# A change to a kernel

A Trainium2 kernel in Tile. Each change is traced through the code before it is run; then its result is given, and at the end why.

## The inputs

From the reference program:

~~~python
kernel_name = 'mk_sandwich_d1_jaxref_r4_c457a6'
~~~

The reference program's inputs, by name, type and shape:

~~~text
L0_attn_x: float32 [1, 4096, 256]
L0_attn_w_attn: float32 [768, 256]
L0_attn_b_attn: float32 [768]
L0_attn_la_attn: float32 [32, 256]
L0_attn_lb_attn: float32 [768, 32]
L0_attn_w_proj: float32 [256, 256]
L0_attn_b_proj: float32 [256]
L0_attn_la_proj: float32 [32, 256]
L0_attn_lb_proj: float32 [256, 32]
L0_ffn_qweights: int32 [6, 256, 256]
L0_ffn_scales: float32 [6, 256, 16]
L0_ffn_biases: float32 [6, 256]
L0_ffn_lora_a: float32 [6, 32, 256]
L0_ffn_lora_b: float32 [6, 256, 32]
L0_ffn_ln_gamma: float32 [3, 256]
L0_ffn_ln_beta: float32 [3, 256]
~~~

## The kernel

This version passes the check below.

~~~python
from contextlib import ExitStack
from itertools import chain
import concourse.bass as bass
import concourse.tile as tile
from concourse import mybir
from concourse._compat import with_exitstack
from concourse.bass import ds, ts
from concourse.masks import make_identity
F32 = mybir.dt.float32
I32 = mybir.dt.int32
F32R = mybir.dt.float32r
AF = mybir.ActivationFunctionType
ALU = mybir.AluOpType
AX = mybir.AxisListType
PSUM = bass.MemoryType.PSUM
DRAM = bass.MemoryType.DRAM
P = 128
NEG = -3.0e38
EPS = 1e-5
LEAD = 6
ORDER = (
    "1010451027632103021012342016023107234120431023750340511327470715263445610463206271753523"
    "640572046752142556701463746522157315674523603146543657363745465766775467"
)
@with_exitstack
def tile_layer(
    ctx: ExitStack,
    tc: tile.TileContext,
    x: bass.AP,
    w_attn_t: bass.AP,
    b_attn: bass.AP,
    la_attn: bass.AP,
    lb_attn_t: bass.AP,
    w_proj_t: bass.AP,
    b_proj: bass.AP,
    la_proj: bass.AP,
    lb_proj_t: bass.AP,
    qweights: bass.AP,
    scales: bass.AP,
    biases: bass.AP,
    lora_a: bass.AP,
    lora_b_t: bass.AP,
    ln_gamma: bass.AP,
    ln_beta: bass.AP,
    out: bass.AP,
):
    nc = tc.nc
    T, C = x.shape
    H, HD, R = 16, 16, 32
    G = H // 4
    CH = 512
    NT = CH // P
    NCH = T // CH
    NC = C // P
    NB = ln_gamma.shape[0]
    GS = C // scales.shape[2]
    VW = HD + 1
    LORA_SCALE = 0.5
    SM_SCALE = 1.0 / 4.0
    const = ctx.enter_context(tc.tile_pool(name="const", bufs=1))
    small = ctx.enter_context(tc.tile_pool(name="small", bufs=3))
    dram = ctx.enter_context(tc.tile_pool(name="dram", bufs=1, space=DRAM))
    first = ctx.enter_context(ExitStack())
    def until_phase_two(name, **where):
        return first.enter_context(tc.tile_pool(name=name, reuse_waits="tile", **where))
    prepared = until_phase_two("prepared", bufs=2)
    work = until_phase_two("work", bufs=2)
    kv = until_phase_two("kv", bufs=1)
    stacks = until_phase_two("stacks", bufs=2)
    ps_m = until_phase_two("ps_m", bufs=3, space=PSUM)
    ps_sc = until_phase_two("ps_sc", bufs=2, space=PSUM)
    ps_av = until_phase_two("ps_av", bufs=1, space=PSUM)
    def misc(name="misc"):
        return ps_m.tile([P, 512], F32, tag="one", name=name)
    def stage(shape, dtype=F32):
        return work.tile(shape, dtype, tag="stage", name="stage", bufs=3)
    ident = const.tile([P, P], F32, name="ident")
    make_identity(nc, ident)
    mask = const.tile([P, CH], F32, name="mask")
    nc.gpsimd.memset(mask, 0.0)
    nc.gpsimd.affine_select(
        out=mask[:, ds(CH - P, P)],
        in_=mask[:, ds(CH - P, P)],
        pattern=[[-1, P]],
        compare_op=ALU.is_ge,
        fill=NEG,
        base=0,
        channel_multiplier=1,
    )
    neg_half = const.tile([P, NT], F32, name="neg_half")
    nc.gpsimd.memset(neg_half, -0.5)
    maxima = [const.tile([P, NT, 2, HD * 4], F32, name=f"maxima{i}") for i in range(2)]
    for t in maxima:
        nc.gpsimd.memset(t, 0.0)
    ones = const.tile([P, 2, P], F32R, name="ones")
    xs = {}
    def load_x(ch):
        xs[ch] = prepared.tile([P, NT, C], F32, tag="x", name="x_sb")
        nc.sync.dma_start(xs[ch], x[ts(ch, CH), :].rearrange("(t p) c -> p t c", p=P))
    load_x(0)
    la_a = work.tile([R, 2, C], F32, tag="y", name="la_a", bufs=2)
    lb_a = prepared.tile([R, 4 * C], F32, tag="tok", name="lb_a")
    w_qkv = const.tile([P, NC, 3 * C], F32, name="w_qkv")
    w_p = const.tile([P, NC, C], F32, name="w_p")
    raws = [stage([P, NC, C]) for _ in range(4)]
    def load_weight(i, queue):
        src = w_proj_t if i == 3 else w_attn_t[:, ts(i, C)]
        queue.dma_start(raws[i], src.rearrange("(c p) o -> p c o", p=P))
    def fold(i, cs=range(NC)):
        for c in cs:
            ps = misc()[:, :C]
            nc.tensor.matmul(
                ps,
                lhsT=la_a[:, i // 3, ts(c, P)],
                rhs=lb_a[:, ts(i, C)],
                start=True,
                stop=True,
            )
            dst = w_p[:, c, :] if i == 3 else w_qkv[:, c, ts(i, C)]
            nc.vector.tensor_tensor(dst, ps, raws[i][:, c, :], ALU.add)
    nc.scalar.dma_start(la_a[:, 0, :], la_attn)
    nc.scalar.dma_start(lb_a[:, 0 : 3 * C], lb_attn_t)
    load_weight(0, nc.scalar)
    load_weight(1, nc.scalar)
    b_row = work.tile([1, 2 * C], F32, tag="o", name="b_row", bufs=2)
    nc.sync.dma_start(b_row, b_attn[0 : 2 * C].rearrange("(a o) -> a o", a=1))
    load_weight(2, nc.sync)
    load_x(1)
    nc.vector.tensor_scalar(la_a[:, 0, :], la_a[:, 0, :], LORA_SCALE, None, ALU.mult)
    where = const.tile([P, 2], F32, name="where")
    b_all = const.tile([P, 8], F32, name="b_all")
    b_qk, b_stack = b_all[:, :4], b_all[:, 4:]
    is_low = const.tile([P, 2], F32, name="is_low")
    b_low = const.tile([P, 4], F32, name="b_low")
    w_stack = work.tile([P, NC, 2, 2 * P], F32, tag="p", name="w_stack", bufs=5)
    b_four = work.tile([1, 4 * P], F32, tag="o", name="b_four", bufs=2)
    def four_times(engine, dst, src):
        engine.tensor_copy(
            dst.rearrange("p (h r d) -> p h r d", r=4, d=HD),
            src.rearrange("p (h r d) -> p h r d", r=1, d=HD).to_broadcast(
                [dst.shape[0], 4, 4, HD]
            ),
        )
    def stack_weights(i):
        for c in range(NC):
            four_times(nc.gpsimd, w_stack[:, c, i, :], w_qkv[:, c, ds(i * C, 4 * HD)])
    def small_constants():
        for i in range(2):
            four_times(nc.vector, b_four[:, ts(i, 2 * P)], b_row[:, ds(i * C, 4 * HD)])
        ps = misc()
        for i in range(4):
            nc.tensor.matmul(
                ps[:, i : i + 1],
                lhsT=b_row[:, ts(i, P)],
                rhs=ident[0:1, 0:1],
                start=True,
                stop=True,
            )
            nc.tensor.matmul(
                ps[:, 4 + i : 5 + i],
                lhsT=b_four[:, ts(i, P)],
                rhs=ident[0:1, 0:1],
                start=True,
                stop=True,
            )
        nc.vector.tensor_copy(b_all, ps[:, :8])
        rows = ident.rearrange("p (i m n d) -> p i m n d", m=2, n=2, d=HD)
        nc.vector.tensor_reduce(is_low[:, 0:1], rows[:, :, 1], AX.XYZ, ALU.add)
        nc.vector.tensor_reduce(is_low[:, 1:2], rows[:, :, :, 1], AX.XYZ, ALU.add)
        nc.vector.tensor_tensor(
            b_low.rearrange("p (i q) -> p i q", q=2),
            b_stack.rearrange("p (i q) -> p i q", q=2),
            is_low.rearrange("p (i q) -> p i q", q=1).to_broadcast([P, 2, 2]),
            ALU.mult,
        )
        picks = ident.rearrange("p (i q) -> p i q", i=2)
        for p in range(2):
            nc.vector.tensor_reduce(
                where[:, p : p + 1], picks[:, :, ds(2 * p, 2)], AX.XY, ALU.add
            )
        nc.vector.tensor_copy(
            ones, where.rearrange("p (a b) -> p a b", b=1).to_broadcast([P, 2, P])
        )
    b_p = const.tile([P, 1, C], F32, name="b_p")
    b_f1 = const.tile([P, NB, C], F32, name="b_f1")
    f_vecs = const.tile([P, NC, 3 * NB], F32, name="f_vecs")
    def for_phase_two():
        nc.sync.dma_start(la_a[:, 1, :], la_proj)
        nc.sync.dma_start(lb_a[:, 3 * C :], lb_proj_t)
        load_weight(3, nc.sync)
        nc.sync.dma_start(b_p[:, 0, :], b_proj.partition_broadcast(P))
        b_v = small.tile([P, NC, 1], F32, tag="b_v", name="b_v", bufs=1)
        nc.sync.dma_start(b_v[:, :, 0], b_attn[ds(2 * C, C)].rearrange("(c p) -> p c", p=P))
        for b in range(NB):
            nc.sync.dma_start(b_f1[:, b, :], biases[2 * b].partition_broadcast(P))
        f_rows = const.tile([3 * NB, C], F32, name="f_rows")
        nc.sync.dma_start(f_rows[0:NB, :], ln_gamma)
        nc.sync.dma_start(f_rows[NB : 2 * NB, :], ln_beta)
        for b in range(NB):
            nc.sync.dma_start(
                f_rows[2 * NB + b : 2 * NB + b + 1, :], biases[2 * b + 1 : 2 * b + 2, :]
            )
        yield
        nc.vector.tensor_scalar(la_a[:, 1, :], la_a[:, 1, :], LORA_SCALE, None, ALU.mult)
        for c in range(NC):
            fold(3, [c])
            yield
        rows = work.tile([P, NC, P], F32, tag="o", name="rows", bufs=2)
        nc.vector.tensor_copy(rows, b_v.to_broadcast([P, NC, P]))
        ps = misc()[:, :C]
        for c in range(NC):
            nc.tensor.matmul(
                ps, lhsT=rows[:, c, :], rhs=w_p[:, c, :], start=c == 0, stop=c == NC - 1
            )
        nc.vector.tensor_tensor(b_p[:, 0, :], b_p[:, 0, :], ps, ALU.add)
        yield
        ps = misc()
        for c in range(NC):
            nc.tensor.transpose(
                ps[:, ts(c, 3 * NB)], f_rows[:, ts(c, P)], ident[: 3 * NB, : 3 * NB]
            )
        nc.vector.tensor_copy(f_vecs.rearrange("p c n -> p (c n)"), ps[:, : NC * 3 * NB])
        yield
    w_f = [const.tile([P, NC, C], F32, name=f"w_f{i}") for i in range(2 * NB)]
    def ffn_weight(i):
        raw = stage([P, NC, C], I32)
        nc.sync.dma_start(raw, qweights[i].rearrange("(c p) d -> p c d", p=P))
        sc = small.tile([P, NC * C // GS, 1], F32, tag="sc", name="sc", bufs=2)
        for c in range(NC):
            n = C // GS
            nc.sync.dma_start(sc[:, ts(c, n), 0], scales[i, ts(c, P), :])
        lab = work.tile([R, 2, C], F32, tag="y", name="lab", bufs=2)
        nc.sync.dma_start(lab[:, 0, :], lora_a[i])
        nc.sync.dma_start(lab[:, 1, :], lora_b_t[i])
        yield
        w = stage([P, NC * C // GS, GS])
        nc.gpsimd.tensor_scalar(
            w.rearrange("p g e -> p (g e)"),
            raw.rearrange("p c d -> p (c d)"),
            1.0 / 7.5,
            -1.0,
            ALU.mult,
            ALU.add,
        )
        nc.gpsimd.tensor_tensor(w, w, sc.to_broadcast([P, NC * C // GS, GS]), ALU.mult)
        wv = w.rearrange("p (c g) e -> p c (g e)", c=NC)
        yield
        for c in range(NC):
            ps = misc()[:, :C]
            nc.tensor.matmul(
                ps, lhsT=lab[:, 0, ts(c, P)], rhs=lab[:, 1, :], start=True, stop=False
            )
            for o in range(NC):
                nc.tensor.matmul(
                    ps[:, ts(o, P)],
                    lhsT=wv[:, o, ts(c, P)],
                    rhs=ident,
                    start=False,
                    stop=o == NC - 1,
                )
            nc.scalar.copy(w_f[i][:, c, :], ps)
            yield
    def row_stats(mv, src, tiles=range(NT)):
        for t in tiles:
            st = small.tile([P, 6], F32, tag="st", name="st", bufs=4)
            nc.vector.bn_stats(st, src[:, t, :])
            nc.vector.bn_aggr(mv[:, t, :], st)
    def row_scales(mv, rstd, shift):
        nc.gpsimd.tensor_scalar(shift, mv[:, :, 1], EPS, None, ALU.add)
        nc.gpsimd.tensor_tensor(rstd, shift, neg_half, ALU.pow)
        nc.gpsimd.tensor_tensor(shift, mv[:, :, 0], rstd, ALU.mult)
        nc.gpsimd.tensor_scalar(shift, shift, -1.0, None, ALU.mult)
    def scaled(dst, src, rstd, shift, tiles=range(NT)):
        for t in tiles:
            nc.scalar.activation(
                dst[:, t, :],
                src[:, t, :],
                AF.Identity,
                bias=shift[:, t : t + 1],
                scale=rstd[:, t : t + 1],
            )
    def to_features(src, c):
        ps = misc()
        for t in range(NT):
            nc.tensor.transpose(ps[:, ts(t, P)], src[:, t, ts(c, P)], ident)
        return ps
    def tok():
        return prepared.tile([P, NT, C], F32, tag="tok", name="tok")
    vs, ys = {}, {}
    kds, qds, qss, kss = {}, {}, {}, {}
    def project(xnT, f, i, dst):
        halves = [
            prepared.tile([P, CH], F32R, tag=f"half{n}", name=f"half{n}", bufs=3) for n in range(2)
        ]
        ps = misc()
        for c in range(NC):
            nc.tensor.matmul(
                ps,
                lhsT=w_qkv[:, c, ds(i * C + f * P, P)],
                rhs=xnT[:, c, :],
                start=c == 0,
                stop=c == NC - 1,
            )
        bias = b_qk[:, 2 * i + f : 2 * i + f + 1]
        nc.scalar.activation(halves[0], ps, AF.Identity, bias=bias, scale=1.0)
        nc.vector.scalar_tensor_tensor(
            halves[1],
            ps,
            bias,
            halves[0].bitcast(F32),
            ALU.add,
            ALU.subtract,
        )
        rows = dst.rearrange("(h r d) t -> r h d t", r=4, d=HD)[:, ds(f * P // HD, P // HD)]
        for r in range(4):
            half = halves[r % 2 if i else r // 2]
            nc.sync.dma_start(rows[r].bitcast(F32), half.bitcast(F32))
    def stack(xnT, i, pair, t):
        ps = misc()
        for c in range(NC):
            nc.tensor.matmul(
                ps,
                lhsT=w_stack[:, c, i, ts(pair, P)],
                rhs=xnT[:, c, :],
                start=c == 0,
                stop=c == NC - 1,
            )
        dst = t[:, pair, :]
        at = 2 * i + pair
        nc.scalar.activation(
            dst, ps, AF.Identity, bias=b_low[:, at : at + 1], scale=is_low[:, i : i + 1]
        )
        nc.vector.scalar_tensor_tensor(
            dst,
            ps,
            b_stack[:, at : at + 1],
            dst.bitcast(F32),
            ALU.add,
            ALU.subtract,
        )
    def fetch(tag, src, g, bufs):
        t = stacks.tile([P, 2, CH], F32R, tag=tag, name=tag, bufs=bufs)
        nc.sync.dma_start(
            t.bitcast(F32), src.rearrange("(g p r) t -> g r p t", g=G, p=2)[g].bitcast(F32)
        )
        return t
    def prep(ch):
        mv = small.tile([P, NT, 2], F32, tag="mv", name="mv")
        rstd, shift = (small.tile([P, NT], F32, tag=n, name=n) for n in ("rstd", "shift"))
        pieces = [range(0, NT, 2), range(1, NT, 2)]
        for tiles in pieces:
            row_stats(mv, xs[ch], tiles)
            yield
        row_scales(mv, rstd, shift)
        xn = tok()
        for tiles in pieces:
            scaled(xn, xs[ch], rstd, shift, tiles)
            yield
        if ch and ch + 1 < NCH:
            load_x(ch + 1)
        xnT = prepared.tile([P, NC, CH], F32, tag="xnT", name="xnT")
        for c in range(NC):
            nc.scalar.copy(xnT[:, c, :], to_features(xn, c))
            yield
        qds[ch] = dram.tile([4 * C, CH], F32R, tag="qd", name="qd", bufs=3)
        kds[ch] = dram.tile([4 * C, CH], F32R, name=f"kd{ch}")
        vs[ch] = kv.tile([P, NT, H * VW + HD], F32, name=f"v{ch}")
        for f in range(NC):
            for i in range(2):
                project(xnT, f, i, (qds, kds)[i][ch])
                yield
            if ch == f == 0:
                qss[0, 0], k0 = (
                    stacks.tile([P, 2, CH], F32R, tag=tag, name=tag, bufs=bufs)
                    for tag, bufs in (("qs", 3), ("ks", 11))
                )
                kss[0, 0] = {0: k0}
                qss[0, 1], kss[0, 1] = fetch("qs", qds[0], 1, 3), {0: fetch("ks", kds[0], 1, 11)}
                for pair in range(2):
                    for i in range(2):
                        stack(xnT, i, pair, k0 if i else qss[0, 0])
                        yield
        v = vs[ch]
        heads = v[:, :, : H * VW].rearrange("p t (h e) -> p t h e", e=VW)
        nc.gpsimd.memset(heads[:, :, :, HD : HD + 1], 1.0)
        nc.gpsimd.memset(v[:, :, H * VW :], 0.0)
        for t0 in range(0, NT, 2):
            ps = misc().rearrange("p (t o) -> p t o", t=2)
            for i in range(2):
                for c in range(NC):
                    nc.tensor.matmul(
                        ps[:, i, :],
                        lhsT=xnT[:, c, ts(t0 + i, P)],
                        rhs=w_qkv[:, c, 2 * C :],
                        start=c == 0,
                        stop=c == NC - 1,
                    )
            nc.scalar.copy(
                heads[:, t0 : t0 + 2, :, 0:HD], ps.rearrange("p t (h d) -> p t h d", d=HD)
            )
            yield
    mss = {}
    groups = [(ch, g) for ch in range(NCH) for g in range(G)]
    def stacks_of(ch, g, kc):
        if (ch, g) not in qss:
            qss[ch, g], kss[ch, g] = fetch("qs", qds[ch], g, 3), {}
        if kc not in kss[ch, g]:
            kss[ch, g][kc] = fetch("ks", kds[kc], g, 11)
    def maxima_of(ch, g):
        stacks_of(ch, g, ch)
        qs, ks = qss[ch, g], kss[ch, g]
        parts = small.tile([P, NT, 4, NCH], F32, tag="parts", name="parts", bufs=2)
        order = [ch, *range(ch)]
        for kc, following in zip(order, [*order[1:], None]):
            stacks_of(ch, g, kc)
            if following is not None:
                stacks_of(ch, g, following)
            elif (ch, g) != groups[-1]:
                n = ch * G + g + 1
                stacks_of(*groups[n], groups[n][0])
            uses = [[(t, pair, 0, CH)] for t in range(NT) for pair in range(2)]
            if kc == ch:
                uses = [[(3, pair, 0, CH)] for pair in range(2)]
                uses += [[(2, pair, 0, 3 * P), (0, pair, 3 * P, P)] for pair in range(2)]
                uses += [[(1, pair, 2 * P * pair, 2 * P) for pair in range(2)]]
            for use in uses:
                pss = [misc("sc_max") for _ in range(2)]
                for t, pair, at, w in use:
                    for i in range(2):
                        rows = ds(64 * i, 64)
                        nc.tensor.matmul(
                            pss[i][:, ds(at, w)],
                            lhsT=qs[rows, pair, ts(t, P)],
                            rhs=ks[kc][rows, pair, :w],
                            start=True,
                            stop=True,
                        )
                for i, ps in enumerate(pss):
                    for t, pair, at, w in use:
                        part = parts[:, t, 2 * pair + i, kc : kc + 1]
                        if kc < ch:
                            nc.vector.tensor_reduce(part, ps, AX.X, ALU.max)
                            continue
                        masked = small.tile([P, CH], F32, tag="masked", name="masked", bufs=1)
                        nc.vector.tensor_tensor_reduce(
                            out=masked[:, :w],
                            in0=ps[:, ds(at, w)],
                            in1=mask[:, CH - w :],
                            scale=1.0,
                            scalar=NEG,
                            op0=ALU.add,
                            op1=ALU.max,
                            accum_out=part,
                        )
                if kc != max(ch - 1, 0) or use is not uses[-1]:
                    yield
        top = small.tile([P, NT, 4], F32, tag="top", name="top", bufs=2)
        nc.vector.tensor_reduce(
            top.rearrange("p t j -> p (t j)"),
            parts.rearrange("p t j k -> p (t j) k")[:, :, : ch + 1],
            AX.X,
            ALU.max,
            negate=True,
        )
        m = maxima[(ch * G + g) % 2]
        high, low = (m[:, :, :, ds(n, 2, 2)].rearrange("p t i q -> p t q i") for n in range(2))
        top = top.rearrange("p t (q i) -> p t q i", i=2)
        nc.vector.tensor_copy(high.bitcast(F32R), top)
        nc.vector.tensor_tensor(low, top, high, ALU.subtract)
        yield
    def spread_maxima(ch, g):
        m = maxima[(ch * G + g) % 2]
        ps = misc()
        for t in range(NT):
            nc.tensor.transpose(
                ps[:, ts(t, P)], m[:, t, :, :].rearrange("p i e -> p (i e)"), ident
            )
        ms = work.tile([P, CH], F32R, tag="ms", name="ms", bufs=2)
        nc.scalar.copy(ms, ps)
        mss[ch, g] = ms
    avs, outs, yds = {}, {}, {}
    def uses_of(ch):
        own = NT * ch
        uses = [[(own, pair, 0)] for pair in range(2)]
        uses += [[(own + 1, pair, 0), (own + 3, pair, 3 * P)] for pair in range(2)]
        uses += [[(own + 2, pair, 2 * P * pair) for pair in range(2)]]
        return uses + [[(kt, pair, 0)] for kt in range(own) for pair in range(2)]
    def pieces_of(ch):
        own = NT * ch
        return [[own], [own + 1, own + 3], [own + 2], *([kt] for kt in range(own))]
    def first_query(ch, kt):
        return max(0, kt - NT * ch) * P
    found = {}
    def scores(ch, g, use):
        qs, ks, ms = qss[ch, g], kss[ch, g], mss[ch, g]
        ps = ps_sc.tile([P, 2, 512], F32, tag="sc", name="sc_exp")
        for kt, pair, at in use:
            c0 = first_query(ch, kt)
            for i in range(2):
                rows = ds(64 * i, 64)
                nc.tensor.matmul(
                    ps[:, i, ds(at, CH - c0)],
                    lhsT=ks[kt // NT][rows, pair, ts(kt % NT, P)],
                    rhs=qs[rows, pair, c0:],
                    start=True,
                    stop=False,
                )
            for i in range(2):
                rows = ds(64 * i, 64)
                nc.tensor.matmul(
                    ps[:, i, ds(at, CH - c0)],
                    lhsT=ones[rows, pair, :],
                    rhs=ms[rows, c0:],
                    start=False,
                    stop=True,
                )
        pr = work.tile([P, 2, CH], F32, tag="p", name="probs", bufs=5)
        nc.scalar.activation(pr, ps, AF.Exp, scale=SM_SCALE)
        for kt, pair, at in use:
            if kt >= NT * ch:
                nc.gpsimd.affine_select(
                    out=pr[:, :, ds(at, P)],
                    in_=pr[:, :, ds(at, P)],
                    pattern=[[0, 2], [1, P]],
                    compare_op=ALU.is_ge,
                    fill=0.0,
                    base=0,
                    channel_multiplier=-1,
                )
            found[ch, g, kt, pair] = pr, at - first_query(ch, kt)
    def values(ch, g, piece):
        pieces = pieces_of(ch)
        if piece == 0:
            avs[ch, g] = ps_av.tile([P, CH], F32, tag="av", name="av")
        av = avs[ch, g]
        for kt in pieces[piece]:
            c0 = first_query(ch, kt)
            for j in range(4):
                pr, shift = found[ch, g, kt, j // 2]
                nc.tensor.matmul(
                    av[ts(j, 32), c0:],
                    lhsT=vs[kt // NT][:, kt % NT, ds((4 * g + j) * VW, 32)],
                    rhs=pr[:, j % 2, c0 + shift : CH + shift],
                    start=piece == 0,
                    stop=piece == len(pieces) - 1,
                )
        if piece == len(pieces) - 1:
            o = outs[ch, g] = work.tile([P, CH], F32, tag="o", name="o", bufs=2)
            nc.scalar.copy(o, avs.pop((ch, g)))
    def finish(ch, g):
        o = outs.pop((ch, g))
        ps = misc()
        for t in range(NT):
            nc.tensor.transpose(ps[:, ts(t, P)], o[:, ts(t, P)], ident)
        rows = ps.rearrange("p (t j e) -> p t j e", t=NT, e=32)
        rden = small.tile([P, NT, 4, 1], F32, tag="rden", name="rden", bufs=2)
        nc.vector.reciprocal(rden, rows[:, :, :, HD : HD + 1])
        if g == 0:
            ys[ch] = work.tile([P, NT, C], F32, tag="y", name="y", bufs=2)
        nc.vector.tensor_tensor(
            ys[ch][:, :, ts(g, 4 * HD)].rearrange("p t (j d) -> p t j d", d=HD),
            rows[:, :, :, 0:HD],
            rden.to_broadcast([P, NT, 4, HD]),
            ALU.mult,
        )
        if g == G - 1:
            yds[ch] = dram.tile([P, NT, C], F32, name=f"yd{ch}")
            nc.sync.dma_start(yds[ch], ys.pop(ch))
    def tail(ch, kept, work, psum):
        def banks():
            return psum.tile([P, 2, 512], F32, tag="ps", name="ps")
        def tok():
            return work.tile([P, NT, C], F32, tag="u", name="u", bufs=10)
        def features(src):
            ps = banks()
            for c in range(NC):
                for t in range(NT):
                    nc.tensor.transpose(ps[:, c, ts(t, P)], src[:, t, ts(c, P)], ident)
            return ps
        def linear(srcT, w):
            ps = banks().rearrange("p b (t o) -> p (b t) o", t=2)
            for t in range(NT):
                for c in range(NC):
                    nc.tensor.matmul(
                        ps[:, t, :],
                        lhsT=srcT[:, c, ts(t, P)],
                        rhs=w[:, c, :],
                        start=c == 0,
                        stop=c == NC - 1,
                    )
            return ps
        def norm_of(src, shift="shift"):
            mv = kept.tile([P, NT, 2], F32, tag="mv", name="mv")
            rstd, shift = (
                kept.tile([P, NT], F32, tag=name, name=name) for name in ("rstd", shift)
            )
            row_stats(mv, src)
            row_scales(mv, rstd, shift)
            return rstd, shift
        y = work.tile([P, NT, C], F32, tag="y", name="y", bufs=NCH)
        (nc.gpsimd if ch < NCH - 1 else nc.sync).dma_start(y, yds[ch])
        xt = kept.tile([P, NT, C], F32, tag="xt", name="xt")
        nc.sync.dma_start(xt, x[ts(ch, CH), :].rearrange("(t p) c -> p t c", p=P))
        yield
        yT = work.tile([P, NC, CH], F32, tag="fm", name="fm", bufs=7)
        nc.scalar.copy(yT, features(y))
        yield
        a = tok()
        nc.vector.tensor_tensor(a, linear(yT, w_p), b_p.to_broadcast([P, NT, C]), ALU.add)
        rstd, shift_a = norm_of(a, "shift_a")
        yield
        for t in range(NT):
            nc.vector.scalar_tensor_tensor(
                xt[:, t, :], a[:, t, :], rstd[:, t : t + 1], xt[:, t, :], ALU.mult, ALU.add
            )
        rstd, shift = norm_of(xt)
        yield
        h = tok()
        scaled(h, xt, rstd, shift)
        yield
        hT = kept.tile([P, NC, CH], F32, tag="hT", name="hT")
        nc.scalar.copy(hT, features(h))
        yield
        for b in range(NB):
            u = tok()
            nc.vector.tensor_tensor(
                u,
                linear(hT, w_f[2 * b]),
                b_f1[:, b : b + 1, :].to_broadcast([P, NT, C]),
                ALU.add,
            )
            rstd, shift = norm_of(u)
            yield
            scaled(u, u, rstd, shift)
            yield
            gT = work.tile([P, NC, CH], F32, tag="fm", name="fm", bufs=7)
            ps = features(u)
            for c in range(NC):
                nc.scalar.activation(
                    gT[:, c, :],
                    ps[:, c, :],
                    AF.Gelu,
                    bias=f_vecs[:, c, NB + b : NB + b + 1],
                    scale=f_vecs[:, c, b : b + 1],
                )
            yield
            ps = banks()
            for o in range(NC):
                for c in range(NC):
                    nc.tensor.matmul(
                        ps[:, o, :],
                        lhsT=w_f[2 * b + 1][:, c, ts(o, P)],
                        rhs=gT[:, c, :],
                        start=c == 0,
                        stop=c == NC - 1,
                    )
            for o in range(NC):
                nc.vector.scalar_tensor_tensor(
                    hT[:, o, :],
                    ps[:, o, :],
                    f_vecs[:, o, 2 * NB + b : 2 * NB + b + 1],
                    hT[:, o, :],
                    ALU.add,
                    ALU.add,
                )
            yield
        ps = banks().rearrange("p b (t c) -> p (b t) c", t=2)
        for t in range(NT):
            for c in range(NC):
                nc.tensor.transpose(ps[:, t, ts(c, P)], hT[:, c, ts(t, P)], ident)
        rstd, shift = norm_of(ps)
        nc.gpsimd.tensor_tensor(shift, shift, shift_a, ALU.add)
        yield
        z = tok()
        scaled(z, ps, rstd, shift)
        yield
        nc.vector.tensor_tensor(z, z, xt, ALU.add)
        nc.sync.dma_start(out[ts(ch, CH), :].rearrange("(t p) c -> p t c", p=P), z)
    def run(steps):
        for _ in steps:
            pass
    def steps_of(steps, count):
        for _ in range(count):
            next(steps, None)
    begin = [0]
    for ch, _ in groups:
        begin.append(begin[-1] + len(uses_of(ch)))
    dues = []
    for n, (ch, g) in enumerate(groups):
        since, until = (
            max(0, begin[i] - (LEAD if i > G else LEAD // 2)) if i >= 0 else 0 for i in (n - 1, n)
        )
        steps = len(uses_of(ch))
        dues += [since + i * (until - since) // steps for i in range(steps)]
    stream = chain.from_iterable(maxima_of(*group) for group in groups)
    computing = ("PE", "DVE", "Activation", "Pool")
    computing = {getattr(mybir.EngineType, e) for e in computing}
    with tc.manual_schedule(engines=computing):
        made = 0
        def maxima_until(use):
            nonlocal made
            while made < len(dues) and dues[made] <= use:
                next(stream)
                made += 1
        own, following, late = prep(0), prep(1), for_phase_two()
        small_constants()
        steps_of(own, 2)
        for i in range(2):
            fold(i)
        steps_of(own, 2)
        for i in range(2):
            stack_weights(i)
        steps_of(own, 2)
        steps_of(following, 2)
        steps_of(own, 1)
        steps_of(following, 1)
        steps_of(own, 1)
        steps_of(following, 1)
        steps_of(own, 4)
        for i, _ in enumerate(uses_of(0)):
            next(stream)
            made += 1
            if i:
                steps_of(own, 1)
            else:
                fold(2)
        steps_of(late, 1)
        spread_maxima(0, 0)
        others, count, done, until = iter(()), 0, 0, 1
        def others_of(ch):
            others, count, until = iter(()), 0, (G - 1) * len(uses_of(ch)) - 2 * LEAD
            if ch == 0:
                others, count, until = chain(following, late), 12, G * len(uses_of(ch))
            if ch + 2 < NCH:
                others, count = chain(others, prep(ch + 2)), count + 12
            if ch < 2 * NB:
                weights = ffn_weight(ch)
                if ch:
                    next(weights)
                others, count = chain(others, weights), count + (3 if ch else 4)
            return others, count, until
        every = [(n, i) for n, group in enumerate(groups) for i in range(len(uses_of(group[0])))]
        behind = []
        for turn in range(0, len(every), 2):
            ready = len(behind)
            for n, i in every[turn : turn + 2]:
                ch, g = groups[n]
                uses = uses_of(ch)
                scores(ch, g, uses[i])
                for piece, kts in enumerate(pieces_of(ch)):
                    last = max(j for j, use in enumerate(uses) if any(k[0] in kts for k in use))
                    if last == i:
                        behind.append((ch, g, piece))
            maxima_until(turn)
            for piece in behind[:ready]:
                values(*piece)
            del behind[:ready]
            maxima_until(turn + 1)
            for n, i in every[turn : turn + 2]:
                ch, g = groups[n]
                size = len(uses_of(ch))
                if g == i == 0:
                    others, count, until = others_of(ch)
                    done = 0
                if i == max(3, size - 4) and n + 1 < len(groups):
                    spread_maxima(*groups[n + 1])
                if i == 3 and n:
                    finish(*groups[n - 1])
                if i != 3 and i != size - 4:
                    now = count * min(g * size + i + 1, until) // until - done
                    done += now
                    for _ in range(now):
                        next(others, None)
        for piece in behind:
            values(*piece)
        finish(*groups[-1])
    first.close()
    def of_phase_two(name, **where):
        return ctx.enter_context(tc.tile_pool(name=name, reuse_waits="tile", **where))
    work = of_phase_two("turned", bufs=4)
    kept = of_phase_two("kept", bufs=NCH)
    psum = of_phase_two("ps", bufs=4, space=PSUM)
    steps = [tail(ch, kept, work, psum) for ch in range(NCH)]
    run(next(s) for s in steps)
    with tc.manual_schedule(engines=computing):
        for ch in ORDER:
            next(steps[int(ch)], None)
_SHAPE = (1, 4096, 256)
def kernel(**inputs):
    import concourse.bacc as bacc
    import numpy as np
    from concourse.bass_utils import run_bass_kernel_spmd
    a = {k.split("_", 2)[2]: np.asarray(v) for k, v in inputs.items()}
    given = {
        "x": a["x"].reshape(_SHAPE[1:]),
        "w_attn_t": a["w_attn"].T,
        "b_attn": a["b_attn"],
        "la_attn": a["la_attn"],
        "lb_attn_t": a["lb_attn"].T,
        "w_proj_t": a["w_proj"].T,
        "b_proj": a["b_proj"],
        "la_proj": a["la_proj"],
        "lb_proj_t": a["lb_proj"].T,
        "qweights": a["qweights"],
        "scales": a["scales"],
        "biases": a["biases"],
        "lora_a": a["lora_a"],
        "lora_b_t": a["lora_b"].transpose(0, 2, 1),
        "ln_gamma": a["ln_gamma"],
        "ln_beta": a["ln_beta"],
    }
    nc = bacc.Bacc("TRN2", target_bir_lowering=False, num_devices=1)
    arrays, args = {}, []
    for name, v in given.items():
        v = np.ascontiguousarray(v)
        arrays[f"in_{name}_dram"] = v
        args.append(
            nc.dram_tensor(
                f"in_{name}_dram", v.shape, mybir.dt.from_np(v.dtype), kind="ExternalInput"
            ).ap()
        )
    args.append(nc.dram_tensor("out_dram", _SHAPE[1:], F32, kind="ExternalOutput").ap())
    with tile.TileContext(nc) as tc:
        tile_layer(tc, *args)
    r = run_bass_kernel_spmd(nc, [arrays], core_ids=[0])
    return r.results[0]["out_dram"].reshape(_SHAPE)
~~~

## The check

Each version is built for the chip and then run in the instruction-level simulator with its race detector on. The run must end, and the outputs must be finite and agree with the reference within bounds. A version can fail by a data race, a semaphore race, a deadlock, NaN or inf, wrong values, a read of memory that it has not written, or a refusal by the build. The simulator fills memory that was never written with NaN and refuses most reads of bytes that still belong to an earlier tile. Tile gives a tile its slot at its first write; tiles of one tag take their slots in the order in which the code first writes them, while other ready work may be reordered; a deadlock over slots is found when the kernel is built.

## Change 1, to the kernel above

~~~diff
--- before.py
+++ after.py
@@ -491,29 +491,31 @@
     def first_query(ch, kt):
         return max(0, kt - NT * ch) * P
     found = {}
-    def scores(ch, g, use):
+    def open_use(ch, g, use):
+        return ch, g, use, ps_sc.tile([P, 2, 512], F32, tag="sc", name="sc_exp")
+    def scores(opened, i):
+        ch, g, use, ps = opened
         qs, ks, ms = qss[ch, g], kss[ch, g], mss[ch, g]
-        ps = ps_sc.tile([P, 2, 512], F32, tag="sc", name="sc_exp")
+        rows = ds(64 * i, 64)
         for kt, pair, at in use:
             c0 = first_query(ch, kt)
-            for i in range(2):
-                rows = ds(64 * i, 64)
-                nc.tensor.matmul(
-                    ps[:, i, ds(at, CH - c0)],
-                    lhsT=ks[kt // NT][rows, pair, ts(kt % NT, P)],
-                    rhs=qs[rows, pair, c0:],
-                    start=True,
-                    stop=False,
-                )
-            for i in range(2):
-                rows = ds(64 * i, 64)
-                nc.tensor.matmul(
-                    ps[:, i, ds(at, CH - c0)],
-                    lhsT=ones[rows, pair, :],
-                    rhs=ms[rows, c0:],
-                    start=False,
-                    stop=True,
-                )
+            columns = ds(at, CH - c0)
+            nc.tensor.matmul(
+                ps[:, i, columns],
+                lhsT=ks[kt // NT][rows, pair, ts(kt % NT, P)],
+                rhs=qs[rows, pair, c0:],
+                start=True,
+                stop=False,
+            )
+            nc.tensor.matmul(
+                ps[:, i, columns],
+                lhsT=ones[rows, pair, :],
+                rhs=ms[rows, c0:],
+                start=False,
+                stop=True,
+            )
+    def close_use(opened):
+        ch, g, use, ps = opened
         pr = work.tile([P, 2, CH], F32, tag="p", name="probs", bufs=5)
         nc.scalar.activation(pr, ps, AF.Exp, scale=SM_SCALE)
         for kt, pair, at in use:
@@ -528,23 +530,37 @@
                     channel_multiplier=-1,
                 )
             found[ch, g, kt, pair] = pr, at - first_query(ch, kt)
-    def values(ch, g, piece):
+    last_values = None
+    def values(ch, g, piece, half):
+        nonlocal last_values
         pieces = pieces_of(ch)
-        if piece == 0:
+        begins, ends = piece == half == 0, half == 1 and piece == len(pieces) - 1
+        if begins:
             avs[ch, g] = ps_av.tile([P, CH], F32, tag="av", name="av")
         av = avs[ch, g]
+        rows = ds(64 * half, 64)
         for kt in pieces[piece]:
             c0 = first_query(ch, kt)
             for j in range(4):
                 pr, shift = found[ch, g, kt, j // 2]
-                nc.tensor.matmul(
+                made = nc.tensor.matmul(
                     av[ts(j, 32), c0:],
-                    lhsT=vs[kt // NT][:, kt % NT, ds((4 * g + j) * VW, 32)],
-                    rhs=pr[:, j % 2, c0 + shift : CH + shift],
-                    start=piece == 0,
-                    stop=piece == len(pieces) - 1,
+                    lhsT=vs[kt // NT][rows, kt % NT, ds((4 * g + j) * VW, 32)],
+                    rhs=pr[rows, j % 2, c0 + shift : CH + shift],
+                    start=begins,
+                    stop=ends,
                 )
-        if piece == len(pieces) - 1:
+                if last_values is not None and last_values[0] != half:
+                    tc.add_manual_dep(
+                        made.ins,
+                        last_values[1],
+                        mybir.DependencyInfo(
+                            mybir.DependencyClass.Sync, mybir.DependencyReason.DATA
+                        ),
+                        reason="two row tiles, one bank",
+                    )
+                last_values = half, made.ins.name
+        if ends:
             o = outs[ch, g] = work.tile([P, CH], F32, tag="o", name="o", bufs=2)
             nc.scalar.copy(o, avs.pop((ch, g)))
     def finish(ch, g):
@@ -741,21 +757,46 @@
             return others, count, until
         every = [(n, i) for n, group in enumerate(groups) for i in range(len(uses_of(group[0])))]
         behind = []
+        def begin_use(at):
+            n, i = every[at]
+            return at, open_use(*groups[n], uses_of(groups[n][0])[i])
+        def end_use(begun):
+            at, opened = begun
+            close_use(opened)
+            n, i = every[at]
+            ch, g = groups[n]
+            uses = uses_of(ch)
+            for piece, kts in enumerate(pieces_of(ch)):
+                last = max(j for j, use in enumerate(uses) if any(k[0] in kts for k in use))
+                if last == i:
+                    behind.append((ch, g, piece))
+        def values_of(pieces, half):
+            for piece in pieces:
+                values(*piece, half)
+        odd = None
         for turn in range(0, len(every), 2):
-            ready = len(behind)
-            for n, i in every[turn : turn + 2]:
-                ch, g = groups[n]
-                uses = uses_of(ch)
-                scores(ch, g, uses[i])
-                for piece, kts in enumerate(pieces_of(ch)):
-                    last = max(j for j, use in enumerate(uses) if any(k[0] in kts for k in use))
-                    if last == i:
-                        behind.append((ch, g, piece))
+            pieces = behind[:]
+            del behind[:]
+            waits = any(piece == 0 for _, _, piece in pieces)
+            if odd is not None:
+                scores(odd[1], 1)
+                end_use(odd)
+            even = begin_use(turn)
+            if not waits:
+                values_of(pieces, 0)
+            scores(even[1], 1)
             maxima_until(turn)
-            for piece in behind[:ready]:
-                values(*piece)
-            del behind[:ready]
+            if waits:
+                values_of(pieces, 0)
+            scores(even[1], 0)
+            end_use(even)
+            odd = begin_use(turn + 1)
+            if not waits:
+                values_of(pieces, 1)
+            scores(odd[1], 0)
             maxima_until(turn + 1)
+            if waits:
+                values_of(pieces, 1)
             for n, i in every[turn : turn + 2]:
                 ch, g = groups[n]
                 size = len(uses_of(ch))
@@ -771,8 +812,11 @@
                     done += now
                     for _ in range(now):
                         next(others, None)
+        scores(odd[1], 1)
+        end_use(odd)
         for piece in behind:
-            values(*piece)
+            for half in range(2):
+                values(*piece, half)
         finish(*groups[-1])
     first.close()
     def of_phase_two(name, **where):
~~~

### Trace

1. Hunks in order.
   - `scores` splits into `open_use` (names a `ps_sc` tile, 2 banks), `scores(opened, i)` (matmuls on rows `64*i` into bank `i`) and `close_use` (exp, `affine_select`, tag "p").
   - `values` gains `half`: K becomes 64 rows at 0 or 64, `start`/`stop` change, and a manual Sync dependency is added. It touches the single `ps_av` bank.
   - The main loop is re-ordered: half 1 of the odd use moves into the next turn, and the halves of values are spread.
   - The drain closes the odd use and runs both halves of what is left.

2. Scores arithmetic. `ps[:, i, columns]` is [128, up to 512] fp32, one bank per `i`. For each `(kt, pair, at)`, `start=True, stop=False` is followed by `start=False, stop=True` on the same columns. With two entries in one use (own+1 at 0, width 384; own+3 at 384, width 128), the second start clears bits of the bank only after the first group has closed. Row tile 0 always meets bank 0 of a slot and row tile 64 always bank 1, so the two row tiles share no bank. The sums equal the old ones.

3. Does every exp see both halves? Even use T: `scores(even[1], 1)`, `scores(even[1], 0)`, then `end_use(even)`. Odd use T+1: `scores(odd[1], 0)`, and next turn `scores(odd[1], 1)` and `end_use(odd)`. The last odd use is closed after the loop. Each chunk has 4 groups of 5+8ch uses, so `len(every)` is even and `turn + 1` exists.

4. `ps_sc` with 2 slots. Use T takes the slot of T-2, whose exp was issued in the previous turn. T+1 takes that of T-1, whose exp was issued at the start of turn T. No slot waits for a later instruction.

5. Tag "p", 5 slots. In turn T, `behind` holds the pieces made ready by uses T-3 and T-2. Every use serves a piece ready at itself or at the next use (pairs 0/1, 2/3, 4 alone, 5/6, ...). The probs of T-1 need those of T-6 freed: that piece is ready by T-5 and both halves ran in turn T-2 at the latest. The probs of T need T-5 freed: ready by T-4, turn T-2 again. Both writes are therefore free of this turn's values, and the half 1 that comes after `end_use(even)` blocks nothing.

6. Single av slot: can a group's last piece and the next group's piece 0 fall into one list? Then half 0 of the new group would wait for a copy behind its own half 1, a deadlock. The last piece becomes ready at use L = size-1, and the next piece 0 at i=1, so L+2. A list covers two neighbouring uses, so never both. Even L=4: last piece in turn 6, piece 0 (use 6) in turn 8. Odd L=9: turn 12, then piece 0 (use 11) in turn 14. The copy `nc.scalar.copy(o, avs.pop(...))` is issued before the new av is written. The final list covers three uses, 58 to 60 of the last group (size 61), and has no piece 0.

7. Accumulation bits in av. `begins` is true only for piece 0, half 0, whose kt is `own` with c0=0: 512 columns in each of four quadrants, one start per quadrant. Half 1 and all later pieces have start false and add onto set bits. Had half 1 kept `start=piece == 0`, half 0 would be lost; `piece == half == 0` avoids that. The narrower pieces always come later. `ends` lies on half 1 of the last piece, before the copy.

8. Two row tiles in one bank. The Trainium skill's PSUM page says two TensorE writes from different row tiles into one bank × quadrant collide, and software must order them. Queue order is not enough. The new code compares `last_values[0] != half` and gives the first matmul after a change a Sync dependency on the name of the last matmul of the other half. Later matmuls of that half sit behind it in the queue, and the skill's TensorE page says matmuls complete in program order, so one wait covers all earlier ones. `last_values` persists through turns and groups, so half 1 → half 0 of the next turn is covered too. The dependency goes from the later instruction to an earlier name, so no cycle forms. Whether a same-engine Sync edge yields a real wait is builder behaviour not printed, but class `Sync` asks for it.

9. Operand legality. lhsT is [64, 32], rhs [64, up to 512], both fp32 starting at partition 0 or 64; the output starts at 32j with 32 partitions. Row start 64 and column start 32j are both permitted tile positions. Names: `last_values` is bound in the enclosing function; `made` in `values` is local and does not disturb the counter of `maxima_until`.

10. Moved reads of qs, ks and ms. Does a blocked fetch on the sync queue close a cycle? The tightest case is group 3: its first maxima step is due at use 7 and fetches qs of group 4, which needs qs of group 1 (3 slots). That tile's last reader is use 9, half 1, now at the head of turn 10 instead of turn 8. PE work before that is maxima of group 3 (tiles fetched at due 2), `late` steps and two `row_stats` of `prep(2)`. By the count 28*(p+1)//20, the projects of `following` end by p=4 and those of `prep(2)` are steps 19 to 22, at p=14 and 15. Nothing there needs a later sync DMA.
   Group 6 fetches qs of group 7 at due 32, between the halves of use 32, the last reader of group 4; the PE proceeds to half 0 without that tile.
   For ks in chunk 7, tile j+3 of the next group is fetched 3 uses after the last use of tile j, and its readers come 8 uses later. A turn of delay fits.

11. ms has 2 slots: the spread at i=3 frees on group n-1, finished four uses earlier, including its late half. `finish` at i=3 is use L+4; for odd L this is turn L+3, where both halves ran before the inner loop, so `outs` exists. For "o", `rows` at p=7 comes after o of group 0 in turn 6; o of group 1 is written in turn 12, after `finish` of group 0 in turn 8.

12. Weighing. Slots, bits, order of first writes and the drain all hold. The riskiest access is the second row tile's write into the av bank, closed by the `tc.add_manual_dep` with `DependencyClass.Sync`; a bank race would be the first failure if that edge gave no wait. The forecast is a pass.

Verdict before the run: it passes the check (chance of passing: 79 in 100).

### Result

The version failed with a data race.

~~~text
PsumBankConflict: PSUM bank conflict (core 0): PE WRITE(av_607) and the earlier PE WRITE(av_607) both use PSUM bank 7, partitions 0-31, and nothing orders them: the earlier instruction is PE instruction #135 and engine PE is only synchronized with PE instructions through #133. PSUM collision: two Tensor Engine matmuls from different row tiles (stationary operands at SBUF partitions 0 and 64, tiling mode 64x32) write the same PSUM bank quadrant (partitions 0-31 and 0-31) without ordering. The PE array runs different row tiles of one tiling mode concurrently; on trn2 this is NRT error 1004 (PSUM_COLLISION) at 4 or more fp32 columns per matmul and silently wrong sums at 1-2 columns.
Prior Instruction I-608 :  PE Matmult wait:S[Pool_49]>=22 out=[dt.float32@av_607_set:[[512, 32], [1, 512]]] in=[dt.float32@probs_451_set:[[1024, 64], [1, 512]], dt.float32@v0_226_set:[[1152, 64], [1, 32]]] start_tensor_calc=True stop_tensor_calc=False tile_size=(64, 32) tile_position=(0, 0) 
Current Instruction I-637 :  PE Matmult out=[dt.float32@av_607_set:[[512, 32], [1, 512]]] in=[dt.float32@probs_451_set+65536:[[1024, 64], [1, 512]], dt.float32@v0_226_set+73728:[[1152, 64], [1, 32]]] start_tensor_calc=False stop_tensor_calc=False tile_size=(64, 32) tile_position=(64, 0) 
~~~

## Trying a fix

Steps 8 and 12 named this collision and doubted the edge. I-608 (#135, row tile 0) and I-637 (row tile 64) write av_607 in bank 7; I-637 carries no wait, with PE synchronized only through #133. Separate banks per half remove the pair and keep the row tiles concurrent.

~~~diff
--- before.py
+++ after.py
@@ -68,5 +68,5 @@
     kv = until_phase_two("kv", bufs=1)
     stacks = until_phase_two("stacks", bufs=2)
-    ps_m = until_phase_two("ps_m", bufs=3, space=PSUM)
+    ps_m = until_phase_two("ps_m", bufs=2, space=PSUM)
     ps_sc = until_phase_two("ps_sc", bufs=2, space=PSUM)
     ps_av = until_phase_two("ps_av", bufs=1, space=PSUM)
@@ -531,11 +531,9 @@
                 )
             found[ch, g, kt, pair] = pr, at - first_query(ch, kt)
-    last_values = None
     def values(ch, g, piece, half):
-        nonlocal last_values
         pieces = pieces_of(ch)
-        begins, ends = piece == half == 0, half == 1 and piece == len(pieces) - 1
-        if begins:
-            avs[ch, g] = ps_av.tile([P, CH], F32, tag="av", name="av")
+        begins, ends = piece == 0, piece == len(pieces) - 1
+        if begins and half == 0:
+            avs[ch, g] = ps_av.tile([P, 2, CH], F32, tag="av", name="av")
         av = avs[ch, g]
         rows = ds(64 * half, 64)
@@ -544,6 +542,6 @@
             for j in range(4):
                 pr, shift = found[ch, g, kt, j // 2]
-                made = nc.tensor.matmul(
-                    av[ts(j, 32), c0:],
+                nc.tensor.matmul(
+                    av[ts(j, 32), half, c0:],
                     lhsT=vs[kt // NT][rows, kt % NT, ds((4 * g + j) * VW, 32)],
                     rhs=pr[rows, j % 2, c0 + shift : CH + shift],
@@ -551,17 +549,9 @@
                     stop=ends,
                 )
-                if last_values is not None and last_values[0] != half:
-                    tc.add_manual_dep(
-                        made.ins,
-                        last_values[1],
-                        mybir.DependencyInfo(
-                            mybir.DependencyClass.Sync, mybir.DependencyReason.DATA
-                        ),
-                        reason="two row tiles, one bank",
-                    )
-                last_values = half, made.ins.name
-        if ends:
+        if ends and half == 1:
             o = outs[ch, g] = work.tile([P, CH], F32, tag="o", name="o", bufs=2)
-            nc.scalar.copy(o, avs.pop((ch, g)))
+            nc.scalar.copy(o, av[:, 0, :])
+            nc.vector.tensor_tensor(o, o, av[:, 1, :], ALU.add)
+            del avs[ch, g]
     def finish(ch, g):
         o = outs.pop((ch, g))
~~~

Each bank of av now meets one row tile, starts once per quadrant at piece 0 over all 512 columns, and is summed into o with one PSUM input. PSUM stays at 2 + 4 + 2 = 8 banks. The new risk is ps_m with two slots: maxima_of holds exactly two, and every other misc tile is read before the next is written, so a slot deadlock is unlikely. A pass is likely. Chance of passing: 83 in 100.

The patched version passed the check.

The run confirms that a separate bank per row tile cures the collision; the patched version was not run on a chip. The two row tiles stay free to overlap, and the drain is mended by the same lines. Given up are one of three `ps_m` slots and the single evacuation: the av slot is now freed only after an added Vector add. No run tested the `bufs=2` hunk alone.

## Why change 1 failed

The deciding rule, from the message and the Trainium skill's PSUM page, is that different row tiles of one tiling mode writing one bank × quadrant need explicit ordering; between two matmuls that write one tile Tile adds none beyond queue order. Before the change K was 128, so av met a single row tile. A chip is likely harmed: the message gives error 1004 at four or more fp32 columns, and these matmuls write up to 512.

The trace in hindsight. Step 8 went wrong. It found the right hazard, the right rule and the right pair, then closed it with "class `Sync` asks for it", having just written that whether such an edge yields a real wait "is builder behaviour not printed". A requested dependency was taken for an emitted wait.

By the message nothing else stood behind it: PE was synchronized with its own instructions only through #133. The run does not show why the edge gave no wait. The Scalar read of av, `nc.scalar.copy(o, avs.pop((ch, g)))`, which has to wait for the matmuls, is issued only under `if ends`, so it could not separate the halves of piece 0. The scores keep each row tile in its own bank through `ps[:, i, ...]`; the patched version gives av the same layout. Step 8 also leaned on matmuls completing in program order, which helps only once a wait exists.

Step 12 then called this access closed by that call. The slot counts of steps 4 to 6, the start flags of step 7 and the even number of uses in step 3 (1056 in all) recount correctly; the message does not test them. Step 10 wrongly counts two `row_stats` as PE work: they issue only Vector instructions. The failure does not turn on that.

To carry over. When a change lets different row tiles of one tiling mode write one PSUM bank × quadrant, whether or not they accumulate, look for an actual completion wait or an explicit drain between the tiles, or give each row tile its own bank; a manual dependency between two matmuls is not by itself evidence of a wait.
